# A change to a kernel

A Trainium2 kernel in Tile. Each change is traced through the code before it is run; then its result is given, and at the end why.

## The inputs

The reference program's inputs, by name, type and shape:

~~~text
L0_attn_hidden_states: float32 [8, 256, 128]
L0_attn_Wq: float32 [256, 128]
L0_attn_Wk: float32 [256, 128]
L0_attn_Wv: float32 [1024, 128]
L0_attn_Wo: float32 [128, 1024]
L0_attn_g_weight: float32 [64]
L0_ffn_gate_w: float32 [2, 128]
L0_ffn_w1: float32 [2, 128, 512]
L0_ffn_b1: float32 [2, 512]
L0_ffn_w2: float32 [2, 512, 128]
L0_ffn_b2: float32 [2, 128]
L0_ffn_sw1: float32 [128, 512]
L0_ffn_sb1: float32 [512]
L0_ffn_sw2: float32 [512, 128]
L0_ffn_sb2: float32 [128]
L1_attn_W_qkv: float32 [128, 384]
L1_attn_W_o: float32 [128, 128]
L1_ffn_Wg: float32 [8, 128]
L1_ffn_W1: float32 [8, 256, 128]
L1_ffn_W2: float32 [8, 256, 128]
L1_ffn_W3: float32 [8, 128, 256]
~~~

## The kernel

This version passes the check below. Parts that the changes do not touch are left out, as marked.

~~~python
import math
from contextlib import ExitStack
import numpy as np
import concourse.bass as bass
import concourse.tile as tile
from concourse import mybir
from concourse.masks import make_identity
from concourse._compat import with_exitstack
F32 = mybir.dt.float32
BF16 = mybir.dt.bfloat16
I32 = mybir.dt.int32
AF = mybir.ActivationFunctionType
ALU = mybir.AluOpType
AX = mybir.AxisListType
P = 128
B, T, D = 8, 256, 128
NT = B * T // P
TG = 4
NG = NT // TG
GW = TG * P
NH = 16
FD = 16
HD = 64
DH = 8
HID = 512
E, F = 8, 256
NFC = E * F // P
SN = 2 * TG + E - 1
SW = D + 2
SC = 3 * P
NEG = -1e30
LN_EPS = 1e-5
RMS_EPS = 1e-5
HEADS = [8 * f + 2 * i + j for f in range(2) for j in range(2) for i in range(4)]
S_GW, S_WG, S_B1, S_G, S_M2, S_END = 0, 2, 10, 22, 23, 25
C_COS, C_SIN, C_M2, C_M4, C_TRI, C_TWO, C_SEL, C_ONE, C_LOW, C_FULL, C_TILE, C_DEST, C_END = 0, 256, 512, 514, 518, 582, 614, 742, 746, 748, 752, 767, 775
# ... lines 37 to 83 left out
):
    nc = tc.nc
    early = ExitStack()
    dram = ctx.enter_context(tc.tile_pool(name="dram", bufs=1, space=bass.MemoryType.DRAM))
    cpool = ctx.enter_context(tc.tile_pool(name="const", bufs=1))
    xpool = ctx.enter_context(tc.tile_pool(name="x", bufs=6))
    gpool = ctx.enter_context(tc.tile_pool(name="group", bufs=2))
    hpool = ctx.enter_context(tc.tile_pool(name="hidden", bufs=4))
    spool = ctx.enter_context(tc.tile_pool(name="stat", bufs=4))
    first = ExitStack()
    w0pool = first.enter_context(tc.tile_pool(name="first", bufs=1, side="right"))
    layer0 = ExitStack()
    wpool = layer0.enter_context(tc.tile_pool(name="work", bufs=3))
    lpool = layer0.enter_context(tc.tile_pool(name="layer0", bufs=2))
    ps_a = early.enter_context(tc.tile_pool(name="ps_a", bufs=2, space=bass.MemoryType.PSUM))
    ps_m = early.enter_context(tc.tile_pool(name="ps_m", bufs=2, space=bass.MemoryType.PSUM))
    def m_bank(name):
        return ps_m.tile([P, 512], F32, tag="m", name=name)
    turns = [m_bank, m_bank]
    def bank(name):
        f = turns.pop(0)
        turns.append(f)
        return f(name)
    def load(src, cols, name, eng, pool=cpool):
        t = pool.tile([src.shape[0], cols], F32, tag=name, name=name, bufs=1)
        eng.dma_start(t, src)
        return t
    def load_x(g):
        t = xpool.tile([P, TG, D], F32, tag="x", name=f"x0_{g}")
        nc.sync.dma_start(
            t, x[g * GW : (g + 1) * GW, :].rearrange("(t p) d -> p t d", p=P)
        )
        return t
    def load_xt(g):
        t = lpool.tile([P, GW], F32, tag="xt", name=f"xt_{g}", bufs=NG)
        nc.sync.dma_start(t, xt[:, g * GW : (g + 1) * GW])
        return t
    xts = {0: load_xt(0)}
    wqk_sb = load(wqk, 512, "wqk", nc.scalar, lpool)
    sml = load(small, S_END, "sml", nc.gpsimd)
    cst = load(consts, C_END, "cst", nc.gpsimd)
    wv_sb = load(wv, 1024, "wv", nc.scalar, lpool)
    wo_raw = hpool.tile([P, 8 * D], F32, tag="hid", name="wo_raw")
    nc.scalar.dma_start(wo_raw, wo)
    xs = {0: load_x(0)}
    for g in range(1, NG):
        xts[g] = load_xt(g)
        xs[g] = load_x(g)
    w1_sb = load(w1, 3 * HID, "w1", nc.sync, w0pool)
    w2_sb = load(w2, 3 * HID, "w2", nc.sync, w0pool)
    b2_sb = load(b2, D, "b2", nc.gpsimd)
    wqkv_sb = load(wqkv, 3 * D, "wqkv", nc.gpsimd)
    wsw_sb = load(wsw, 2 * D, "wsw", nc.gpsimd)
    wo1_sb = load(wo1, D, "wo1", nc.gpsimd)
    ident = cpool.tile([P, P], F32, tag="ident", name="ident")
    make_identity(nc, ident)
    ident_bf = cpool.tile([P, P], BF16, tag="ident_bf", name="ident_bf")
    nc.vector.tensor_copy(ident_bf, ident)
    def blocks(name, inside, outside, lower):
        t = wpool.tile([P, SC], F32, tag="at", name=name)
        nc.gpsimd.memset(t, inside)
        for c in (0, 256):
            nc.gpsimd.affine_select(
                out=t[:, c : c + P],
                in_=t[:, c : c + P],
                compare_op=ALU.is_ge,
                fill=outside,
                base=0,
                pattern=[[-1 if lower else 1, P]],
                channel_multiplier=1 if lower else -1,
            )
        return t
    causal = lpool.tile([P, 2 * P], F32, tag="causal", name="causal", bufs=1)
    c1 = blocks("c1", 1.0, 0.0, False)
    for a in range(2):
        nc.vector.tensor_copy(causal[:, a * P : (a + 1) * P], c1[:, 0:P])
    neg = blocks("neg", 0.0, NEG, True)
    mask = cpool.tile([P, 4 * P], BF16, tag="mask", name="mask")
    for j in range(4):
        nc.vector.tensor_copy(mask[:, j * P : (j + 1) * P], neg[:, 0:P])
    before = cpool.tile([P, P], BF16, tag="before", name="before")
    nc.gpsimd.memset(before, 1.0)
    nc.gpsimd.affine_select(
        out=before,
        in_=before,
        compare_op=ALU.is_ge,
        fill=0.0,
        base=-1,
        pattern=[[1, P]],
        channel_multiplier=-1,
    )
    ones_bf = cpool.tile([P, P], BF16, tag="ones_bf", name="ones_bf")
    nc.gpsimd.memset(ones_bf, 1.0)
    slots = [
        dram.tile([SN * P, SW if g == NG - 1 else D], F32, tag=f"slots{g}", name=f"slots{g}")
        for g in range(NG)
    ]
    answers = [
        dram.tile(
            [2 * GW if g == NG - 1 else SN * P, D], F32, tag=f"answers{g}", name=f"answers{g}"
        )
        for g in range(NG)
    ]
    empty = cpool.tile([P, SW], F32, tag="empty", name="empty")
    nc.gpsimd.memset(empty, 0.0)
    nc.gpsimd.memset(empty[:, D + 1 : D + 2], 1e6)
    def emptied():
        for t in slots:
            nc.sync.dma_start(
                t.rearrange("(t p) w -> p t w", p=P),
                empty[:, : t.shape[1]].unsqueeze(1).broadcast_to([P, SN, t.shape[1]]),
            )
    def column(name, value):
        t = cpool.tile([P, 1], F32, tag=name, name=name)
        nc.gpsimd.memset(t, value)
        return t
    eps_ln = column("eps_ln", LN_EPS)
    eps_rms = column("eps_rms", RMS_EPS)
    rt_half = column("rt_half", math.sqrt(0.5))
    wo_sb = lpool.tile([P, 8, D], F32, tag="wo", name="wo_sb", bufs=1)
# ... lines 204 to 206 left out
    ones3 = cpool.tile([3, 1], F32, tag="ones3", name="ones3")
    nc.gpsimd.memset(ones3, 1.0)
    b2col = cpool.tile([P, 1], F32, tag="b2col", name="b2col")
    gcol = cpool.tile([P, 1], F32, tag="gcol", name="gcol")
    gdiff = cpool.tile([P, P], F32, tag="gdiff", name="gdiff")
    def network_constants():
        pb = bank("pb")
        nc.tensor.matmul(pb[:, 0:1], b2_sb, ones3, start=True, stop=True)
        nc.vector.tensor_copy(b2col, pb[:, 0:1])
        nc.vector.tensor_sub(gcol, sml[:, S_GW : S_GW + 1], sml[:, S_GW + 1 : S_GW + 2])
        nc.vector.tensor_copy(gdiff, gcol.broadcast_to([P, P]))
    def transposed(src, name, eng, pbank=None, dst=None):
        pt = (pbank or bank)(f"pt_{name}")
        for t in range(TG):
            nc.tensor.transpose(pt[:, t * P : (t + 1) * P], src[:, t, :], ident)
        if dst is None:
            dst = gpool.tile([P, GW], F32, tag="xT", name=f"xT_{name}")
        if eng is nc.scalar:
            nc.scalar.copy(dst, pt)
        else:
            nc.vector.tensor_copy(dst, pt)
        return dst
    def layernorm(r, name, y=None):
        return scaled_rows(r, name, spreads(r, name), y)
    def spreads(r, name):
        n = r.shape[1]
        mv = spool.tile([P, n, 2], F32, tag="mv", name=f"mv_{name}")
        for t in range(n):
            st = spool.tile([P, 6], F32, tag="bn", name=f"bn_{name}_{t}")
            nc.vector.bn_stats(st, r[:, t, :])
            nc.vector.bn_aggr(mv[:, t, :], st)
        sd = spool.tile([P, n], F32, tag="sd", name=f"sd_{name}")
        nc.scalar.activation(sd, mv[:, :, 1], AF.Sqrt, bias=eps_ln)
        rs = spool.tile([P, n], F32, tag="rs", name=f"rs_{name}")
        nc.vector.reciprocal(rs, sd)
        return mv, rs
    def scaled_rows(r, name, spread, y=None):
        mv, rs = spread
        n = r.shape[1]
        if y is None:
            y = xpool.tile([P, n, D], F32, tag="x", name=f"x_{name}")
        for t in range(n):
            nc.vector.tensor_scalar(
                y[:, t, :],
                r[:, t, :],
                mv[:, t, 0:1],
                rs[:, t : t + 1],
                ALU.subtract,
                ALU.mult,
            )
        return y
    SQ_SCALE = 0.25 * math.sqrt(0.5)
    def attention0():
        two = cst[:, C_TWO : C_TWO + 32]
        sel = cst[:, C_SEL : C_SEL + P]
        xsum = spool.tile([P, B], F32, tag="xsum", name="xsum", bufs=1)
        vsum = spool.tile([P, 8, B], F32, tag="vsum", name="vsum", bufs=1)
        rsT = [
            lpool.tile([P, 512], F32, tag=f"rsT{i}", name=f"rsT{i}", bufs=1) for i in range(2)
# ... lines 266 to 269 left out
        def project(g):
            xT = xts[g]
            qTs[g] = lpool.tile([P, 2, GW], F32, tag="qT", name=f"qT_{g}")
            kTs[g] = gpool.tile([P, 4, GW], F32, tag="kT", name=f"kT_{g}")
            vs[g] = [
                hpool.tile([P, 2, NH * HD], F32, tag="hid", name=f"v_{g}_{s}") for s in range(2)
            ]
            def queries(f):
                pq = bank(f"pq_{g}_{f}")
                nc.tensor.matmul(
                    pq, wqk_sb[:, f * P : (f + 1) * P], xT, start=True, stop=True
                )
                nc.scalar.copy(qTs[g][:, f, :], pq)
            def keys(f):
                pk = bank(f"pk_{g}_{f}")
                nc.tensor.matmul(
                    pk, wqk_sb[:, (2 + f) * P : (3 + f) * P], xT, start=True, stop=True
                )
                for j in range(2):
                    nc.vector.tensor_scalar_mul(
                        kTs[g][:, 2 * f + j, :], pk, sml[:, S_M2 + j : S_M2 + j + 1]
                    )
            def values(t, hf):
                pv = bank(f"pv_{g}_{t}_{hf}")
                w = slice(hf * 512, (hf + 1) * 512)
                nc.tensor.matmul(
                    pv, xT[:, t * P : (t + 1) * P], wv_sb[:, w], start=True, stop=True
                )
                nc.scalar.copy(vs[g][t // 2][:, t % 2, w], pv)
# ... lines 299 to 302 left out
            return out
        def sums():
            for g in range(NG):
                nc.vector.tensor_reduce(
# ... lines 307 to 323 left out
        def scores(n):
# ... lines 325 to 327 left out
            ps = ps_q.tile([P, 4, 512], F32, tag="q", name=f"s_{n}")
# ... lines 329 to 345 left out
            at = wpool.tile([P, 4, SC], F32, tag="at", name=f"at_{n}")
# ... lines 347 to 356 left out
        def attend0(n):
            b, s = n // 4, n % 4
            at, v = ats.pop(n), vs[b // 2][b % 2]
            py = ps_a.tile([P, 2, 2, P], F32, tag="a", name=f"py_{n}")
# ... lines 361 to 382 left out
            y = lpool.tile([P, 2, 2, P], F32, tag="y", name=f"y_{n}", bufs=15)
# ... lines 384 to 389 left out
            y2 = lpool.tile([P, 512], F32, tag="y2", name=f"y2_{n}", bufs=4)
# ... lines 391 to 393 left out
        def norms(b):
# ... lines 395 to 399 left out
            st = lpool.tile([P, 512], F32, tag="st", name=f"st_{b}", bufs=1)
            nc.vector.transpose(st, pm)
            sd = spool.tile([P, 16, 2], F32, tag="sdr", name=f"sdr_{b}")
# ... lines 403 to 411 left out
            rs = lpool.tile([P, 512], F32, tag="rs", name=f"rs_{b}", bufs=1)
            nc.vector.transpose(rs, rt)
            rs0[b] = rs
        def spread(b):
            rows = dram.tile([2, 4, 512], F32, tag="norms", name=f"nr_{b}", bufs=2)
            t = lpool.tile([P, 4, 512], F32, tag="bc", name=f"bc_{b}")
            for j in range(2):
                nc.sync.dma_start(rows[j], rs0[b][j:P:32, :])
            for j in range(2):
                nc.sync.dma_start(
                    t[j * HD : (j + 1) * HD], rows[j : j + 1].broadcast_to([HD, 4, 512])
                )
            for s in range(4):
                rs0[b, s] = t[:, s, :]
        def scaled(b, s):
            if b == B - 1:
                pb = bank(f"pbc_{b}{s}")
                r = slice(32 * s, 32 * s + 32)
                nc.tensor.matmul(pb, sel[r, :], rs0[b][r, :], start=True, stop=True)
            else:
                pb = rs0[b, s]
            yn = ys.pop(4 * b + s)
            nc.vector.tensor_mul(yn, yn, pb)
            ys[b, s] = yn.rearrange("p (c t) -> p c t", c=2)
        def outputs(b, q):
# ... lines 437 to 448 left out
            if t == 0:
                rs0["r", g] = gpool.tile([P, TG, D], F32, tag="r", name=f"r0_{g}")
# ... lines 451 to 454 left out
        def drain():
            both = lpool.tile([P, 2, GW], F32, tag="qT", name="x01_0")
            at = {"x0T": both[:, 0, :], "x1T": both[:, 1, :]}
            def buf(name, _):
                if name in at:
                    return at[name]
                return lpool.tile([P, GW], F32, tag="xt", name=f"h_{_}", bufs=NG)
            def f_bank(name):
                return ps_f.tile([P, 512], F32, tag="f", name=name)
            return ffn0(0, buf, f_bank, f_bank, lambda n: n % 2)
# ... lines 465 to 470 left out
        for n in range(n_steps + 8):
# ... lines 472 to 479 left out
            if n == n_steps:
                q_pool.close()
                ps_f = f_pool.enter_context(
                    tc.tile_pool(name="ps_f", bufs=4, space=bass.MemoryType.PSUM)
# ... lines 484 to 517 left out
    def ffn0(g, buf, pbank, obank, even):
        got, hq = {}, {}
        def turn():
            got["x"] = transposed(xs[g], f"f{g}", nc.scalar)
        def split():
            pd = bank(f"pd_{g}")
            nc.tensor.matmul(pd, gdiff, got["x"], start=True, stop=True)
            got[0] = buf("x0T", g)
            nc.vector.scalar_tensor_tensor(
                got[0], pd, 0.0, got["x"], ALU.is_ge, ALU.mult
            )
            got[1] = buf("x1T", g)
            nc.gpsimd.tensor_sub(got[1], got["x"], got[0])
        def up(n):
            k = (8 + n) % 12
            ph = pbank(f"ph_{g}_{n}")
            nc.tensor.matmul(
                ph,
                w1_sb[:, k * P : (k + 1) * P],
                got[("x", 0, 1)[n // 4]],
                start=True,
                stop=True,
            )
            h = hq[n] = buf("hq", f"{g}_{n}")
            bias = sml[:, S_B1 + k : S_B1 + k + 1]
            if even(n):
                nc.scalar.activation(h, ph, AF.Relu, bias=bias)
            else:
                nc.vector.tensor_scalar(h, ph, bias, 0.0, ALU.add, ALU.max)
        def down(n):
            k = (8 + n) % 12
            if n == 0:
                got["o"] = obank(f"pf_{g}")
            nc.tensor.matmul(
                got["o"],
                w2_sb[:, k * P : (k + 1) * P],
                hq.pop(n),
                start=(n == 0),
                stop=(n == 11),
            )
        def back():
            got["y"] = buf("hq", f"{g}_y")
            nc.scalar.activation(got["y"], got["o"], AF.Identity, bias=b2col)
        def ended():
            pt = pbank(f"pb_{g}")
            for t in range(TG):
                w = slice(t * P, (t + 1) * P)
                nc.tensor.transpose(pt[:, w], got["y"][:, w], ident)
            r = got["r"] = gpool.tile([P, TG, D], F32, tag="r", name=f"r1_{g}")
            nc.vector.tensor_add(r, pt.rearrange("p (t d) -> p t d", t=TG), xs[g])
            got["s"] = spreads(r, f"f{g}")
        def normed():
            xs[g] = scaled_rows(got["r"], f"f{g}", got["s"])
        out = [(turn,), (split,), (up, 0), (up, 1)]
        for n in range(2, 12):
            out += [(up, n), (down, n - 2)]
        return out + [(down, 10), (down, 11), (back,), (ended,), (normed,)]
    def in_line(lists):
        out = lists[0][:4]
        for i, pieces in enumerate(lists):
            body, ends = pieces[4:-2], pieces[-2:]
            if i + 1 < len(lists):
                after = lists[i + 1]
                body = body[:-4] + after[0:1] + body[-4:] + after[1:3]
                ends = ends[:1] + after[3:4] + ends[1:]
            out += body + ends
        return out
    def mid(name, g):
        return midpool.tile(
            [P, GW], F32, tag=name, name=f"{name}_{g}", bufs=3 if name == "hq" else 1
        )
    def o_bank(name):
        return ps_o.tile([P, 512], F32, tag="o", name=name)
    def a_bank(name):
        return ps_a.tile([P, 2, T], F32, tag="a", name=name).rearrange("p a t -> p (a t)")
    def q_banks(name):
        return ps_q.tile([P, 2, 512], F32, tag="q", name=name)
    def mid_done():
        nonlocal mpool
        mid_pools.close()
        first.close()
        mpool = ctx.enter_context(tc.tile_pool(name="layer2", bufs=2, side="right", reuse_waits="tile"))
        turns.append(o_bank)
    slot, later = [0], None
    slot_is, shares = {}, {}
    def second_half():
        fixed, queue = {}, []
        def at(s, *piece):
            fixed.setdefault(s, []).append(piece)
        nonlocal later
        later = at
        qms, prs, aug, ysb, yTs, pas, state, rs = {}, {}, {}, {}, {}, {}, {}, {}
        low, high = cst[:, C_LOW : C_LOW + 1], cst[:, C_LOW + 1 : C_LOW + 2]
        maxima = [
            lpool.tile([P, 2, P], F32, tag=f"mx{i}", name=f"mx{i}", bufs=1) for i in range(2)
        ]
        for t in maxima:
            nc.gpsimd.memset(t, 0.0)
        vaug = []
        for i in range(2):
            t = lpool.tile([P, TG, NH, 32], F32, tag=f"vaug{i}", name=f"vaug{i}", bufs=1)
            nc.gpsimd.memset(t, 1.0)
            vaug.append(t)
        rows = [slice(32 * i, 32 * i + 32) for i in range(4)]
        def pairs(name):
            return [
                ps_q.tile([P, 2, 512], F32, tag="q", name=f"{name}_{h}") for h in range(2)
            ]
        def inputs(g):
            rot = {}
            def turn():
                rot["x"] = transposed(xs[g], f"b{g}", nc.scalar)
                qT = lpool.tile([P, 2, GW], F32, tag="rq", name=f"rq_{g}")
                kT = gpool.tile([P, 4, GW], F32, tag="kT", name=f"kr_{g}")
                state[g] = qT, kT, vaug[g % 2]
            def rotated(n, part):
# ... lines 634 to 638 left out
                t = lpool.tile([P, 2, T], F32, tag="part", name=f"part_{g}_{n}{part}")
                nc.vector.scalar_tensor_tensor(
                    t,
                    pq.rearrange("p (s t) -> p s t", s=2),
                    1.0 / math.sqrt(DH) if n == 0 else 1.0,
                    cst[:, tab : tab + T].unsqueeze(1).broadcast_to([P, 2, T]),
                    ALU.mult,
                    ALU.mult,
                )
                rot[n, part] = t
                if part == 1:
                    full = lpool.tile([P, GW], F32, tag="rk", name=f"rk_{g}_{n}", bufs=1)
                    nc.gpsimd.tensor_add(
                        full.rearrange("p (s t) -> p s t", s=2), rot[n, 0], rot[n, 1]
                    )
                    rot[n] = full
            def masked(n):
                qT, kT, _ = state[g]
                if n == 0:
                    for j, rows_kept in enumerate((high, low)):
                        nc.scalar.activation(qT[:, j, :], rot[0], AF.Copy, scale=rows_kept)
                else:
                    for j in range(4):
                        nc.scalar.activation(
                            kT[:, j, :],
                            rot[1],
                            AF.Identity,
                            scale=cst[:, C_M4 + j : C_M4 + j + 1],
                            bias=cst[:, C_ONE + j : C_ONE + j + 1],
                        )
            def values():
                pv = bank(f"pw_{g}")
                for t in range(TG):
# ... lines 672 to 677 left out
                    )
                nc.scalar.copy(
                    vaug[g % 2][:, :, :, 0:DH].rearrange("p t h d -> p (t h) d"),
                    pv.rearrange("p (n d) -> p n d", d=DH),
# ... lines 682 to 738 left out
        def turn_maxima(b):
# ... lines 740 to 743 left out
            qms[b] = lpool.tile([P, 2, T], F32, tag="qm", name=f"qm_{b}")
# ... lines 745 to 753 left out
        def weights(b, part):
# ... lines 755 to 771 left out
            pr = hpool.tile([P, 4, 512], F32, tag="hid", name=f"pr_{b}{part}")
# ... lines 773 to 787 left out
        def attend1(b, j):
            va = state[b // 2][2]
            t, jp, jj = 2 * (b % 2), j // 2, j % 2
            if jj == 0:
                pas[b] = ps_a.tile([P, 2, T], F32, tag="a", name=f"pa_{b}{jp}")
# ... lines 793 to 804 left out
            if j == 0:
                ysb[b] = lpool.tile([P, 4, T], F32, tag="ya", name=f"ya_{b}", bufs=1)
            if jj == 1:
                nc.scalar.copy(ysb[b][:, 2 * jp : 2 * jp + 2, :], pa)
        def turned(b, q):
# ... lines 810 to 815 left out
            den = spool.tile([P, NH, 1], F32, tag="den", name=f"den_{b}{q}")
            nc.vector.reciprocal(den, heads[:, :, DH : DH + 1])
            if q == 0:
                aug[b] = lpool.tile([P, 2, D], F32, tag="y1", name=f"y1_{b}")
# ... lines 820 to 824 left out
        def back1(b):
            y = aug.pop(b)
            pt = bank(f"pyu_{b}")
            for q in range(2):
                nc.tensor.transpose(pt[:, q * P : (q + 1) * P], y[:, q, :], ident)
            yTs[b] = lpool.tile([P, T], F32, tag="y1T", name=f"y1T_{b}")
            nc.scalar.copy(yTs[b], pt[:, :T])
        def ended1(b):
# ... lines 833 to 843 left out
            if s == 0:
                rs[g] = gpool.tile([P, TG, D], F32, tag="r", name=f"r2_{g}")
# ... lines 846 to 852 left out
        def normed1(g, spread):
            pay = None
            if g == NG - 1:
                pay = [
                    route.tile([P, TG, SW], F32, tag=f"pay{r}", name=f"pay{g}{r}", bufs=1)
                    for r in range(2)
                ]
                xs[g] = scaled_rows(rs[g], f"b{g}", spread, pay[0][:, :, 0:D])
                nc.scalar.copy(pay[1][:, :, 0:D], xs[g])
            else:
                xs[g] = scaled_rows(rs[g], f"b{g}", spread)
            routed(g, pay, 12 * g + 22)
        nets = {}
        def routed(g, pay, s):
            turn, scores, chances, count, places = gates(g, xs[g], pay)
            def placed():
                slot_is[g], nets[g] = places()
            late = g == NG - 1
            for i, piece in zip((1, 2, 3, 4, 5) if late else (2, 3, 4, 5, 7), (turn, scores, count, placed, chances)):
                at(s + i, piece)
            for t in range(TG):
                at(s + (6 + t // 2 if late else 8 + t), sent, g, pay, t)
            at(s + (9 if late else 12), begun, g)
        def sent(g, pay, t):
            for r in range(2):
                i = nc.gpsimd.indirect_dma_start(
                    out=slots[g],
                    out_offset=bass.IndirectOffsetOnAxis(
                        ap=slot_is[g][:, t, r : r + 1], axis=0
                    ),
                    in_=pay[r][:, t, :] if pay else xs[g][:, t, :],
                    in_offset=None,
                )
                apart(i, f"slots{g}")
        def begun(g):
            queue.extend(networks(g, nets[g]))
# ... lines 889 to 899 left out
        while s < 6 * B or fixed or queue:
# ... lines 901 to 925 left out
            while n > 0 and queue:
                f, *a = queue.pop(0)
                n -= f(*a) is not False
            if 1 <= k <= 4 and 0 <= b - 1 < B:
                attend1(b - 1, k - 1)
            s += 1
    def gates(g, x3, pay):
        got = {}
        def turn():
            dst = route.tile([P, GW], F32, tag="gT", name=f"gT_{g}", bufs=1)
            got["xT"] = transposed(x3, f"g{g}", nc.scalar, dst=dst)
        def scores():
            pg = bank(f"pe_{g}")
            for t in range(TG):
                nc.tensor.matmul(
                    pg[:, E * t : E * (t + 1)],
                    got["xT"][:, t * P : (t + 1) * P],
                    sml[:, S_WG : S_WG + E],
                    start=True,
                    stop=True,
                )
            got["ranks"] = ranks(g, pg)
        def count():
            got["counts"] = counts(g, got["ranks"][2])
        return (
            turn,
            scores,
            lambda: chances(g, *got["ranks"], pay),
            count,
            lambda: places(g, got["counts"], got["ranks"][3]),
        )
    def ranks(g, pg):
        s = spool.tile([P, TG, E], F32, tag="gs", name=f"gs_{g}")
# ... lines 959 to 962 left out
        gt = spool.tile(shape, F32, tag="gt", name=f"gt_{g}", bufs=1)
        nc.vector.tensor_tensor(gt, other, own, ALU.is_gt)
        ge = spool.tile(shape, F32, tag="ge", name=f"ge_{g}", bufs=1)
        nc.vector.tensor_tensor(ge, other, own, ALU.is_ge)
        ge_f = ge.rearrange("p t a b -> p t (a b)")
        nc.vector.tensor_mul(
            ge_f,
            ge_f,
            cst[:, C_TRI : C_TRI + E * E].unsqueeze(1).broadcast_to([P, TG, E * E]),
        )
        nc.vector.tensor_max(gt, gt, ge)
        rank = spool.tile([P, TG, E], F32, tag="rank", name=f"rank_{g}")
        nc.vector.tensor_reduce(rank, gt, AX.X, ALU.add)
        chosen = route.tile([P, TG + 1, E], BF16, tag="chosen", name=f"chosen_{g}")
        nc.gpsimd.memset(chosen[:, TG, :], 0.0)
        nc.vector.tensor_single_scalar(chosen[:, 0:TG, :], rank, 2.0, op=ALU.is_lt)
        ranked = route.tile([P, TG, 2, E], F32, tag="ranked", name=f"ranked_{g}")
# ... lines 980 to 982 left out
    def chances(g, s, rank, chosen, ranked, pay):
        top = spool.tile([P, TG, 1], F32, tag="top", name=f"top_{g}")
        nc.vector.tensor_reduce(top, s, AX.X, ALU.max)
        nc.vector.tensor_sub(s, s, top.broadcast_to([P, TG, E]))
        ex = spool.tile([P, TG, E], F32, tag="ex", name=f"ex_{g}")
        nc.scalar.activation(ex, s, AF.Exp)
        num = spool.tile([P, TG, E], F32, tag="num", name=f"num_{g}")
        nc.vector.scalar_tensor_tensor(num, rank, 2.0, ex, ALU.is_lt, ALU.mult)
        den = spool.tile([P, TG, 1], F32, tag="gden", name=f"gden_{g}")
        nc.vector.tensor_reduce(den, num, AX.X, ALU.add)
        rec = spool.tile([P, TG, 1], F32, tag="grec", name=f"grec_{g}")
        nc.vector.reciprocal(rec, den)
        gt = spool.tile([P, TG, E], F32, tag="gate", name=f"gate_{g}")
        nc.vector.tensor_mul(gt, num, rec.broadcast_to([P, TG, E]))
        w = spool.tile([P, TG, 2, E], F32, tag="gw", name=f"gw_{g}")
        nc.vector.tensor_mul(w, ranked, gt.unsqueeze(2).broadcast_to([P, TG, 2, E]))
        if pay is None:
            shares[g] = spool.tile([P, TG, 2], F32, tag="share", name=f"share_{g}")
            nc.vector.tensor_reduce(shares[g], w, AX.X, ALU.add)
            return
        for n in range(2):
            nc.vector.tensor_reduce(pay[n][:, :, D : D + 1], w[:, :, n, :], AX.X, ALU.add)
            nc.vector.tensor_copy(
                pay[n][:, :, D + 1], cst[:, C_DEST + n : C_DEST + 2 * TG : 2]
            )
    def counts(g, chosen):
        n = TG
        pc = bank(f"pc1_{g}")
        pcv = pc[:, : E * (n + 1)].rearrange("p (t e) -> p t e", e=E)
        nc.tensor.matmul(
            pc[:, : E * (n + 1)],
            before,
            chosen.rearrange("p t e -> p (t e)"),
            start=True,
            stop=False,
        )
        for t in range(n):
            nc.tensor.matmul(
                pcv[:, t + 1 :, :],
                ones_bf,
                chosen[:, t : t + 1, :].broadcast_to([P, n - t, E]),
                start=False,
                stop=(t == n - 1),
            )
        cnt = spool.tile([P, n + 1, E], F32, tag="cnt", name=f"cnt_{g}", bufs=1)
        nc.vector.tensor_copy(cnt, pcv)
        return cnt
    def places(g, cnt, ranked):
        n = TG
        q = spool.tile([P, E, n], F32, tag="cq", name=f"cq_{g}", bufs=1)
        nc.vector.tensor_tensor(
            q,
            cnt[:, n, :].unsqueeze(2).broadcast_to([P, E, n]),
            cst[:, C_FULL : C_FULL + n].unsqueeze(1).broadcast_to([P, E, n]),
            ALU.is_gt,
        )
        tiles = spool.tile([P, E], F32, tag="tiles", name=f"tiles_{g}", bufs=1)
        nc.vector.tensor_reduce(tiles, q, AX.X, ALU.add)
        w = spool.tile([P, E, E], F32, tag="cw", name=f"cw_{g}", bufs=1)
        nc.vector.tensor_tensor(
            w,
            tiles.unsqueeze(1).broadcast_to([P, E, E]),
            cst[:, C_TRI : C_TRI + E * E].rearrange("p (a b) -> p a b", a=E),
            ALU.mult,
        )
        base = spool.tile([P, E], F32, tag="base", name=f"base_{g}", bufs=1)
        nc.vector.tensor_reduce(base, w, AX.X, ALU.add)
        place = spool.tile([P, n, E], F32, tag="place", name=f"place_{g}", bufs=1)
        nc.vector.scalar_tensor_tensor(
            place,
            base.unsqueeze(1).broadcast_to([P, n, E]),
            float(P),
            cnt[:, 0:n, :],
            ALU.mult,
            ALU.add,
        )
        pick2 = spool.tile([P, n, 2, E], F32, tag="pick2", name=f"pick2_{g}", bufs=1)
        nc.vector.tensor_tensor(
            pick2, ranked, place.unsqueeze(2).broadcast_to([P, n, 2, E]), ALU.mult
        )
        slot = spool.tile([P, n, 2], F32, tag="slot", name=f"slot_{g}", bufs=1)
        nc.vector.tensor_reduce(slot, pick2, AX.X, ALU.add)
        slot_i = spool.tile([P, n, 2], I32, tag="slot_i", name=f"slot_i_{g}", bufs=4)
        nc.vector.tensor_copy(slot_i, slot)
        nc.vector.tensor_add(base, base, tiles)
        u = spool.tile([P, SN, E], F32, tag="cu", name=f"cu_{g}", bufs=1)
        nc.vector.tensor_tensor(
            u,
            base.unsqueeze(1).broadcast_to([P, SN, E]),
            cst[:, C_TILE : C_TILE + SN].unsqueeze(2).broadcast_to([P, SN, E]),
            ALU.is_le,
        )
        nets = spool.tile([P, SN], F32, tag="nets", name=f"nets_{g}", bufs=1)
        nc.vector.tensor_reduce(nets, u, AX.X, ALU.add)
        nets_i = spool.tile([P, SN], I32, tag="nets_i", name=f"nets_i_{g}", bufs=3)
        nc.vector.tensor_scalar_min(nets_i, nets, float(E - 1))
        return slot_i, nets_i
    def apart(i, group):
        tc.declare_no_dep(i.ins, group=group, reason="each row is written once")
        tc.add_to_no_dep_group(group, i.ins)
    ahead = {"rows": [], "weights": []}
    fetched, spent = {"rows": 0, "weights": 0}, {"rows": 0, "weights": 0}
    def fetch(what, used=0):
        spent[what] += used
        while ahead[what] and fetched[what] - spent[what] < {"rows": 2, "weights": 4}[what]:
            f, *a = ahead[what].pop(0)
            f(*a)
            fetched[what] += 1
    def networks(g, nets_i):
        xg, xT, we, hT, di, gs = {}, {}, {}, {}, {}, {}
        n_chunks = -(-SN // TG)
        n_pairs = -(-SN // 2)
        last = g == NG - 1
        width = SW if last else D
        def net(i, engine):
            return nc.values_load(
                nets_i[0:1, i : i + 1],
                engines=[engine],
                min_val=0,
                max_val=E - 1,
                skip_runtime_bounds_check_because="a count of at most 8, and no more than 7",
            )
        def rows(c):
            k = min(TG, SN - c * TG)
            xg[c] = mpool.tile([P, TG, width], F32, tag="xg", name=f"xg_{g}{c}", bufs=3)
            nc.sync.dma_start(
                xg[c][:, :k, :],
                slots[g][c * GW : c * GW + k * P, :].rearrange("(t p) w -> p t w", p=P),
            )
        def weights(i):
            we[i] = mpool.tile([P, 2 * F], F32, tag="we", name=f"we_{g}{i}", bufs=5)
            nc.sync.dma_start(
                we[i],
                e12.rearrange("(e p) f -> e p f", p=P)[
                    bass.ds(net(i, mybir.EngineType.SP), 1)
                ].rearrange("e p f -> p (e f)"),
            )
        def turn_in(c):
            k = min(TG, SN - c * TG)
            pt = bank(f"px_{g}{c}")
            for t in range(k):
                nc.tensor.transpose(pt[:, t * P : (t + 1) * P], xg[c][:, t, 0:D], ident)
            xT[c] = mpool.tile([P, GW], F32, tag="xTs", name=f"xTs_{g}{c}")
            if slot[0] % 2 == 0 and slot[0] < LATE:
                nc.scalar.copy(xT[c][:, : k * P], pt[:, : k * P])
            else:
                nc.vector.tensor_copy(xT[c][:, : k * P], pt[:, : k * P])
            if last:
                gs[c] = spool.tile([P, TG], F32, tag="gs4", name=f"gs4_{g}{c}")
                nc.gpsimd.tensor_copy(gs[c][:, :k], xg[c][:, :k, D])
                di[c] = spool.tile([P, TG], I32, tag="di", name=f"di_{g}{c}")
                nc.gpsimd.tensor_copy(di[c][:, :k], xg[c][:, :k, D + 1])
            fetch("rows", 1)
        def up(i):
            m, a = divmod(i, 2)
            if i not in we:
                return False
            late = slot[0] >= LATE
            n = 2 if late and a == 0 and i + 1 < SN else 1
            ph = q_banks(f"pg_{g}{i}") if late else bank(f"pg_{g}{i}").unsqueeze(1)
            for b in range(n):
                x = xT[i // TG][:, (i % TG + b) * P : (i % TG + b + 1) * P]
                w = we.pop(i + b)
                for c in range(4):
                    cw = slice(c * P, (c + 1) * P)
                    nc.tensor.matmul(ph[:, b, cw], w[:, cw], x, start=True, stop=True)
            if a == 0:
                hT[m] = mpool.tile([P, 2, F], F32, tag="hT", name=f"hT_{g}{m}", bufs=3)
            h = hT[m][:, a : a + n, :]
            sl = mpool.tile([P, 2, F], F32, tag="sl", name=f"sg_{g}{i}")[:, :n, :]
            if late:
                nc.scalar.activation(sl, ph[:, :n, 0:F], AF.Silu)
                nc.vector.tensor_mul(h, ph[:, :n, F : 2 * F], sl)
            else:
                nc.scalar.activation(sl, ph[:, :n, 0:F], AF.Tanh, scale=0.5)
                nc.vector.scalar_tensor_tensor(sl, sl, 1.0, ph[:, :n, 0:F], ALU.add, ALU.mult)
                nc.vector.scalar_tensor_tensor(
                    h, sl, 0.5, ph[:, :n, F : 2 * F], ALU.mult, ALU.mult
                )
            fetch("weights", n)
        def down(m):
            k = min(2, SN - 2 * m)
            po = bank(f"pd1_{g}{m}")
            yg = mpool.tile([P, 2, D], F32, tag="yg", name=f"yg_{g}{m}", bufs=6)
            for a in range(k):
                net_i = net(2 * m + a, mybir.EngineType.PE)
                for c in range(2):
                    nc.tensor.matmul(
                        po[:, a * P : (a + 1) * P],
                        hT[m][:, a, c * P : (c + 1) * P],
                        e3_sb[:, bass.ds(net_i, 1), c * D : (c + 1) * D].rearrange(
                            "p e d -> p (e d)"
                        ),
                        start=(c == 0),
                        stop=(c == 1),
                    )
            if not last:
                nc.scalar.copy(
                    yg[:, :k, :], po[:, : k * P].rearrange("p (a d) -> p a d", a=k)
                )
                nc.sync.dma_start(
                    answers[g][2 * m * P : (2 * m + k) * P, :].rearrange(
                        "(a p) d -> p a d", p=P
                    ),
                    yg[:, :k, :],
                )
            for a in range(k if last else 0):
                c, t = divmod(2 * m + a, TG)
                gt = gs[c][:, t : t + 1]
                if a == 0:
                    nc.vector.tensor_scalar_mul(yg[:, a, :], po[:, a * P : (a + 1) * P], gt)
                else:
                    nc.scalar.activation(
                        yg[:, a, :], po[:, a * P : (a + 1) * P], AF.Copy, scale=gt
                    )
                j = nc.gpsimd.indirect_dma_start(
                    out=answers[g],
                    out_offset=bass.IndirectOffsetOnAxis(ap=di[c][:, t : t + 1], axis=0),
                    in_=yg[:, a, :],
                    in_offset=None,
                    bounds_check=2 * GW - 1,
                    oob_is_err=False,
                )
                apart(j, f"answers{g}")
            if m == n_pairs - 1:
                joined(g)
        ahead["rows"] += [(rows, c) for c in range(n_chunks)]
        ahead["weights"] += [(weights, i) for i in range(SN)]
        fetch("rows")
        fetch("weights")
        out = [(turn_in, 0)]
        for m in range(n_pairs + 2):
            for i in (2 * m, 2 * m + 1):
                if i < SN:
                    out.append((up, i))
                if i == 2 * m and m % 2 == 0 and m // 2 + 1 < n_chunks:
                    out.append((turn_in, m // 2 + 1))
            if m - 2 >= 0:
                out.append((down, m - 2))
        return out
    def joined(g):
        got = {}
        def begin():
            got["y"] = mpool.tile([P, TG, 2, D], F32, tag="yb", name=f"yb_{g}")
        def gathered(t):
            for r in range(2):
                nc.gpsimd.indirect_dma_start(
                    out=got["y"][:, t, r, :],
                    out_offset=None,
                    in_=answers[g],
                    in_offset=bass.IndirectOffsetOnAxis(
                        ap=slot_is[g][:, t, r : r + 1], axis=0
                    ),
                )
        def summed(t):
            y, z = got["y"][:, t, 0, :], got["y"][:, t, 1, :]
            nc.vector.scalar_tensor_tensor(
                y, y, shares[g][:, t, 0:1], xs[g][:, t, :], ALU.mult, ALU.add
            )
            nc.vector.scalar_tensor_tensor(y, z, shares[g][:, t, 1:2], y, ALU.mult, ALU.add)
        def loaded():
            a = answers[g].rearrange("(t p r) d -> p t r d", t=TG, r=2)
            for t in range(TG):
                nc.sync.dma_start(got["y"][:, t], a[:, t])
        def added(ts):
            r, y = got["y"][:, ts, 0, :], got["y"][:, ts, 1, :]
            nc.vector.tensor_add(r, r, y)
            nc.vector.tensor_add(r, r, xs[g][:, ts, :])
        def spread(ts):
            got["s", ts.start] = spreads(got["y"][:, ts, 0, :], f"o{g}{ts.start}")
        def stored(ts):
            y = scaled_rows(
                got["y"][:, ts, 0, :], f"o{g}", got["s", ts.start], got["y"][:, ts, 1, :]
            )
            nc.sync.dma_start(
                out[g * GW + ts.start * P : g * GW + ts.stop * P, :].rearrange(
                    "(t p) d -> p t d", p=P
                ),
                y,
            )
        s, every = slot[0], slice(0, TG)
        if g == NG - 1:
            later(s + 1, begin)
            later(s + 1, loaded)
            for h in range(2):
                for f in (added, spread, stored):
                    later(s + 1, f, slice(2 * h, 2 * h + 2))
        elif s < LATE:
            later(s + 3, begin)
            for t in range(TG):
                later(s + 3 + t, gathered, t)
                later(s + 5 + t, summed, t)
            later(s + 9, spread, every)
            later(s + 11, stored, every)
        else:
            later(s + 1, begin)
            for t in range(TG):
                later(s + 1, gathered, t)
                later(s + 2, summed, t)
            later(s + 2, spread, every)
            later(s + 3, stored, every)
    q_pool, f_pool = ExitStack(), ExitStack()
    ps_q = q_pool.enter_context(tc.tile_pool(name="ps_q", bufs=1, space=bass.MemoryType.PSUM))
    with (
        layer0,
# ... lines 1288 to 1295 left out
    route = ctx.enter_context(tc.tile_pool(name="route", bufs=3, reuse_waits="tile"))
    e3_sb = load(e3, E * F, "e3", nc.sync, route).rearrange("p (e d) -> p e d", e=E)
    lpool = ctx.enter_context(tc.tile_pool(name="layer1", bufs=2, reuse_waits="tile"))
    midpool = mid_pools.enter_context(tc.tile_pool(name="mid", bufs=1, side="right", reuse_waits="tile"))
    ps_q = ctx.enter_context(tc.tile_pool(name="ps_q", bufs=2, space=bass.MemoryType.PSUM, reuse_waits="tile"))
    ps_a = ctx.enter_context(tc.tile_pool(name="ps_a", bufs=1, space=bass.MemoryType.PSUM, reuse_waits="tile"))
    ps_m = ctx.enter_context(tc.tile_pool(name="ps_m", bufs=2, space=bass.MemoryType.PSUM, reuse_waits="tile"))
    ps_o = ctx.enter_context(tc.tile_pool(name="ps_o", bufs=1, space=bass.MemoryType.PSUM, reuse_waits="tile"))
    mpool = None
    FREE, LATE, LAST = 24, 6 * (B + 1), 6 * (B + 1) + 14
    with tc.manual_schedule(
        engines={mybir.EngineType.PE}
    ):
        second_half()
_ORDER = [
# ... lines 1311 to 1326 left out
def laid_out(i):
    def chunks(w, n):
        return w.reshape(n, P, -1).transpose(1, 0, 2).reshape(P, -1)
    order = np.array(
        [128 * n + 32 * a + 8 * ((j - 1) % 4) + d for n in range(2) for a in range(4) for j in range(4) for d in range(DH)]
    )
    w1 = np.concatenate([i["L0_ffn_w1"], i["L0_ffn_sw1"][None]])
    w2 = np.concatenate([i["L0_ffn_w2"], i["L0_ffn_sw2"][None]])
    b1 = np.concatenate([i["L0_ffn_b1"], i["L0_ffn_sb1"][None]])
    qkv = i["L1_attn_W_qkv"]
    return {
# ... lines 1338 to 1342 left out
        "small": np.concatenate(
            [
# ... lines 1345 to 1347 left out
                np.tile(i["L0_attn_g_weight"], 2)[:, None],
# ... lines 1349 to 1351 left out
        ),
        "b2": np.concatenate([i["L0_ffn_b2"], i["L0_ffn_sb2"][None]]),
        "w1": w1.transpose(1, 0, 2).reshape(P, -1),
        "w2": chunks(w2.reshape(12 * P, D), 12),
# ... lines 1356 to 1364 left out
def kernel(**inputs):
    import concourse.bacc as bacc
    from concourse.bass_utils import run_bass_kernel_spmd
    given = laid_out({k: np.asarray(v) for k, v in inputs.items()})
    nc = bacc.Bacc("TRN2", target_bir_lowering=False, num_devices=1)
    arrays, args = {}, []
    for name in _ORDER:
        a = np.ascontiguousarray(given[name])
        arrays[f"in_{name}"] = a
        args.append(
            nc.dram_tensor(
                f"in_{name}", a.shape, mybir.dt.from_np(a.dtype), kind="ExternalInput"
            ).ap()
        )
    args.append(nc.dram_tensor("out_0", (B * T, D), F32, kind="ExternalOutput").ap())
# ... lines 1380 to 1384 left out
~~~

## The check

Each version is built for the chip and then run in the instruction-level simulator with its race detector on. The run must end, and the outputs must be finite and agree with the reference within bounds. A version can fail by a data race, a semaphore race, a deadlock, NaN or inf, wrong values, a read of memory that it has not written, or a refusal by the build. The simulator fills memory that was never written with NaN and refuses most reads of bytes that still belong to an earlier tile. Tile gives a tile its slot at its first write; tiles of one tag take their slots in the order in which the code first writes them, while other ready work may be reordered; a deadlock over slots is found when the kernel is built.

## Change 1, to the kernel above

~~~diff
--- before.py
+++ after.py
@@ -179,10 +179,8 @@
         for g in range(NG)
     ]
     answers = [
-        dram.tile(
-            [2 * GW if g == NG - 1 else SN * P, D], F32, tag=f"answers{g}", name=f"answers{g}"
-        )
-        for g in range(NG)
+        dram.tile([SN * P, D], F32, tag=f"answers{g}", name=f"answers{g}")
+        for g in range(NG - 1)
     ]
     empty = cpool.tile([P, SW], F32, tag="empty", name="empty")
     nc.gpsimd.memset(empty, 0.0)
@@ -593,10 +591,18 @@
     def q_banks(name):
         return ps_q.tile([P, 2, 512], F32, tag="q", name=name)
     def mid_done():
-        nonlocal mpool
+        nonlocal mpool, evens
         mid_pools.close()
         first.close()
         mpool = ctx.enter_context(tc.tile_pool(name="layer2", bufs=2, side="right", reuse_waits="tile"))
+        evens = mpool.tile([P, GW], F32, tag="evens", name="evens", bufs=1)
+        nc.gpsimd.iota(
+            evens,
+            [[2, GW]],
+            base=0,
+            channel_multiplier=0,
+            allow_small_or_imprecise_dtypes=True,
+        )
         turns.append(o_bank)
     slot, later = [0], None
     slot_is, shares = {}, {}
@@ -1003,7 +1009,7 @@
         for n in range(2):
             nc.vector.tensor_reduce(pay[n][:, :, D : D + 1], w[:, :, n, :], AX.X, ALU.add)
             nc.vector.tensor_copy(
-                pay[n][:, :, D + 1], cst[:, C_DEST + n : C_DEST + 2 * TG : 2]
+                pay[n][:, :, D + 1], cst[:, C_DEST : C_DEST + 2 * TG : 2]
             )
     def counts(g, chosen):
         n = TG
@@ -1089,7 +1095,7 @@
             f(*a)
             fetched[what] += 1
     def networks(g, nets_i):
-        xg, xT, we, hT, di, gs = {}, {}, {}, {}, {}, {}
+        xg, xT, we, hT, ygs, ohs, gd = {}, {}, {}, {}, {}, {}, {}
         n_chunks = -(-SN // TG)
         n_pairs = -(-SN // 2)
         last = g == NG - 1
@@ -1128,10 +1134,8 @@
             else:
                 nc.vector.tensor_copy(xT[c][:, : k * P], pt[:, : k * P])
             if last:
-                gs[c] = spool.tile([P, TG], F32, tag="gs4", name=f"gs4_{g}{c}")
-                nc.gpsimd.tensor_copy(gs[c][:, :k], xg[c][:, :k, D])
-                di[c] = spool.tile([P, TG], I32, tag="di", name=f"di_{g}{c}")
-                nc.gpsimd.tensor_copy(di[c][:, :k], xg[c][:, :k, D + 1])
+                gd[c] = spool.tile([P, TG, 2], F32, tag="gd", name=f"gd_{g}{c}")
+                nc.gpsimd.tensor_copy(gd[c][:, :k, :], xg[c][:, :k, D : D + 2])
             fetch("rows", 1)
         def up(i):
             m, a = divmod(i, 2)
@@ -1176,36 +1180,49 @@
                         start=(c == 0),
                         stop=(c == 1),
                     )
-            if not last:
-                nc.scalar.copy(
-                    yg[:, :k, :], po[:, : k * P].rearrange("p (a d) -> p a d", a=k)
-                )
-                nc.sync.dma_start(
-                    answers[g][2 * m * P : (2 * m + k) * P, :].rearrange(
-                        "(a p) d -> p a d", p=P
-                    ),
-                    yg[:, :k, :],
-                )
-            for a in range(k if last else 0):
-                c, t = divmod(2 * m + a, TG)
-                gt = gs[c][:, t : t + 1]
-                if a == 0:
-                    nc.vector.tensor_scalar_mul(yg[:, a, :], po[:, a * P : (a + 1) * P], gt)
+            po = po[:, : k * P].rearrange("p (a d) -> p a d", a=k)
+            if last:
+                matched(m)
+                if m % 2 == 0:
+                    nc.scalar.copy(yg[:, :k, :], po)
                 else:
-                    nc.scalar.activation(
-                        yg[:, a, :], po[:, a * P : (a + 1) * P], AF.Copy, scale=gt
-                    )
-                j = nc.gpsimd.indirect_dma_start(
-                    out=answers[g],
-                    out_offset=bass.IndirectOffsetOnAxis(ap=di[c][:, t : t + 1], axis=0),
-                    in_=yg[:, a, :],
-                    in_offset=None,
-                    bounds_check=2 * GW - 1,
-                    oob_is_err=False,
-                )
-                apart(j, f"answers{g}")
+                    nc.vector.tensor_copy(yg[:, :k, :], po)
+                ygs[m] = yg
+                return
+            nc.scalar.copy(yg[:, :k, :], po)
+            nc.sync.dma_start(
+                answers[g][2 * m * P : (2 * m + k) * P, :].rearrange("(a p) d -> p a d", p=P),
+                yg[:, :k, :],
+            )
             if m == n_pairs - 1:
                 joined(g)
+        def matched(m):
+            for i in range(2 * m, min(2 * m + 2, SN)):
+                c, t = divmod(i, TG)
+                oh = mpool.tile([P, GW], F32, tag="oh", name=f"oh_{g}{i}", bufs=6)
+                nc.gpsimd.tensor_scalar(
+                    oh, evens, gd[c][:, t, 1:2], gd[c][:, t, 0:1], ALU.is_equal, ALU.mult
+                )
+                ohs[i] = oh
+        def placed_back(m):
+            if m == 0:
+                turns.remove(o_bank)
+                ohs["sum"] = o_bank(f"py_{g}")
+            yg = ygs.pop(m)
+            for a in range(min(2, SN - 2 * m)):
+                i = 2 * m + a
+                oh = ohs.pop(i)
+                for t in range(TG):
+                    w = slice(t * P, (t + 1) * P)
+                    nc.tensor.matmul(
+                        ohs["sum"][:, w],
+                        oh[:, w],
+                        yg[:, a, :],
+                        start=(i == 0 and t == 0),
+                        stop=(i == SN - 1 and t == TG - 1),
+                    )
+            if m == n_pairs - 1:
+                ended2(g, ohs["sum"])
         ahead["rows"] += [(rows, c) for c in range(n_chunks)]
         ahead["weights"] += [(weights, i) for i in range(SN)]
         fetch("rows")
@@ -1219,7 +1236,9 @@
                     out.append((turn_in, m // 2 + 1))
             if m - 2 >= 0:
                 out.append((down, m - 2))
-        return out
+            if last and m - 3 >= 0:
+                out.append((placed_back, m - 3))
+        return out + ([(placed_back, n_pairs - 1)] if last else [])
     def joined(g):
         got = {}
         def begin():
@@ -1240,14 +1259,6 @@
                 y, y, shares[g][:, t, 0:1], xs[g][:, t, :], ALU.mult, ALU.add
             )
             nc.vector.scalar_tensor_tensor(y, z, shares[g][:, t, 1:2], y, ALU.mult, ALU.add)
-        def loaded():
-            a = answers[g].rearrange("(t p r) d -> p t r d", t=TG, r=2)
-            for t in range(TG):
-                nc.sync.dma_start(got["y"][:, t], a[:, t])
-        def added(ts):
-            r, y = got["y"][:, ts, 0, :], got["y"][:, ts, 1, :]
-            nc.vector.tensor_add(r, r, y)
-            nc.vector.tensor_add(r, r, xs[g][:, ts, :])
         def spread(ts):
             got["s", ts.start] = spreads(got["y"][:, ts, 0, :], f"o{g}{ts.start}")
         def stored(ts):
@@ -1261,13 +1272,7 @@
                 y,
             )
         s, every = slot[0], slice(0, TG)
-        if g == NG - 1:
-            later(s + 1, begin)
-            later(s + 1, loaded)
-            for h in range(2):
-                for f in (added, spread, stored):
-                    later(s + 1, f, slice(2 * h, 2 * h + 2))
-        elif s < LATE:
+        if s < LATE:
             later(s + 3, begin)
             for t in range(TG):
                 later(s + 3 + t, gathered, t)
@@ -1281,6 +1286,22 @@
                 later(s + 2, summed, t)
             later(s + 2, spread, every)
             later(s + 3, stored, every)
+    def ended2(g, sums):
+        r = gpool.tile([P, TG, D], F32, tag="r", name=f"r2_{g}")
+        for h in range(2):
+            ts = slice(2 * h, 2 * h + 2)
+            nc.vector.tensor_add(
+                r[:, ts, :],
+                sums[:, h * 2 * P : (h + 1) * 2 * P].rearrange("p (t d) -> p t d", t=2),
+                xs[g][:, ts, :],
+            )
+            y = scaled_rows(r[:, ts, :], f"o{g}{h}", spreads(r[:, ts, :], f"o{g}{h}"), r[:, ts, :])
+            nc.sync.dma_start(
+                out[g * GW + h * 2 * P : g * GW + (h + 1) * 2 * P, :].rearrange(
+                    "(t p) d -> p t d", p=P
+                ),
+                y,
+            )
     q_pool, f_pool = ExitStack(), ExitStack()
     ps_q = q_pool.enter_context(tc.tile_pool(name="ps_q", bufs=1, space=bass.MemoryType.PSUM))
     with (
@@ -1301,7 +1322,7 @@
     ps_a = ctx.enter_context(tc.tile_pool(name="ps_a", bufs=1, space=bass.MemoryType.PSUM, reuse_waits="tile"))
     ps_m = ctx.enter_context(tc.tile_pool(name="ps_m", bufs=2, space=bass.MemoryType.PSUM, reuse_waits="tile"))
     ps_o = ctx.enter_context(tc.tile_pool(name="ps_o", bufs=1, space=bass.MemoryType.PSUM, reuse_waits="tile"))
-    mpool = None
+    mpool = evens = None
     FREE, LATE, LAST = 24, 6 * (B + 1), 6 * (B + 1) + 14
     with tc.manual_schedule(
         engines={mybir.EngineType.PE}
~~~

### Trace

1. Hunks, in the diff's order.
 - `answers`: DRAM list of three [SN*P, D] tensors, none for the last group.
 - `mid_done`: adds `evens` [P, 512] F32 in `mpool`, bufs=1, filled by a GpSimd iota.
 - `chances`: destination column taken from `C_DEST : C_DEST + 8 : 2` for both n.
 - `networks`/`turn_in`: `gs4` and `di` replaced by `gd` [P, TG, 2] in `spool`.
 - `down`: last group copies plain products to `yg`, stores `ygs[m]`, returns; its indirect scatters are gone. `matched` writes `oh` (tag "oh", bufs=6, 2048 B); `placed_back` accumulates in the `ps_o` bank.
 - Piece order: `placed_back(m-3)` after `down(m-2)`, one more at the end.
 - `joined`: last-group path gone. `ended2`: sums, norm, two stores, using tag "r".
 - `mpool = evens = None`.

2. `answers` has indices 0 to 2. Who still reads `answers[3]`? In `down`, `return` precedes the store and the `joined(g)` call when `last`. `gathered` sits in `joined`. No printed use with g=3 is left.

3. `evens` binding. `nonlocal mpool, evens` needs a binding in the enclosing function, which `mpool = evens = None` gives. `networks` reads it after `mid_done`, because it also needs `mpool`. The iota pattern `[[2, GW]]` gives 0, 2, ..., 1022 on each partition, the same on all with multiplier 0. These are exact in fp32, and GpSimd writes SBUF, which is legal.

4. Do the destination values match? `shape_constants` is left out. The old `loaded` view was `(t p r)` with r=2, so column 2t+n must hold 2(128t+p)+n. The step-2 slice from `C_DEST` has 4 elements and picks 2(128t+p), equal to 2j for j=128t+p. Both copies of a token name the same j, which is what an addition wants. The output `pay[n][:, :, D + 1]` is [P, 4], matching.

5. Padding rows. `empty` has 0 in columns 0 to D and 1e6 in D+1. For such a slot `is_equal` gives 0, times gate 0. The row's x is 0, so its network output is finite (zero), and 0*0 adds nothing. No NaN enters from unused slot tiles, as `emptied` covers all SN tiles; the line calling it is unseen and unchanged.

6. `gd`: chunks 0..3, k = 4, 4, 4, 3. `gd[c][:, :k, :]` is written; `matched` reads tile i: i=0 is (0,0), i=7 is (1,3), i=14 is (3,2), inside k=3. Does `matched(m)` follow `turn_in(c)`? `turn_in(1)` is at m=0, `turn_in(2)` at m=2, `turn_in(3)` at m=4; `down(6)` with tiles 12 and 13 is at m=8. bufs=4 holds all chunks. The pointer scalars `gd[c][:, t, 1:2]` and `0:1` are [P,1], both fp32, in SBUF with `evens` and `oh`, so no PSUM operand reaches GpSimd. The GpSimd producer of `gd` gets its semaphore from the framework.

7. Slot pressure of `oh` and `yg`. Loop m=2: `down(0)` makes oh0, oh1. m=3: `down(1)` makes oh2, oh3, then `placed_back(0)` consumes two. m=4: oh4, oh5, then `placed_back(1)`. At most four are live against six. The end: m=9 has `down(7)` with i=14 only, `placed_back(6)`, then `placed_back(7)`. `n_pairs`=8, so 0..7 are each placed once. `yg` also has two live of six. No PE instruction in manual order needs an `oh` whose slot waits on a later PE instruction.

8. PSUM bank. `turns.remove(o_bank)`: the list rotates but always holds one `o_bank` after `mid_done`; `bank` pops and appends before calling it. After removal no `o_bank` entry remains. Could `py_3` wait for ever on ps_o, bufs=1? Its previous tile is an earlier `bank()` tile whose reader is already traced: the latest candidates are po of `down(0)` or `down(1)`, copied in the same piece, or a `turn_in` bank, also evacuated within its piece. Later calls never ask for tag "o", so nothing waits on the sum. Banks: ps_q 4, ps_a 1, ps_m 2, ps_o 1, eight in all.

9. Accumulation. i=0, t=0 has start=True: the Trainium skill's PSUM page says this clears the bits of the whole 2 KiB bank over the quadrants written; M=128 covers all four. i=0, t=1: bits in columns 128..255 clear, so it overwrites; t=2, 3 likewise. i=1, t=0: bits set, adds. i=14, t=3: adds, stop. No other start enters this bank, since no bank tile shares it. A single clear is therefore right; a start at each t would have cleared the bits of columns already written, to which i=1 and later must still add.

10. Orientation. lhsT=`oh[:, w]` is [slot, token], rhs=`yg[:, a, :]` is [slot, D]; the result is [token, D] at columns w. Gate times answer, summed over both experts, is the required value. For m=7 only a=0 is read, and `yg[:, :1, :]` is written. `po` is rearranged to [P, k, D] after the matmuls that slice it, and both copies match in shape.

11. `ended2`. `sums` columns h*256..h*256+255 as (t d) with t=2 match ts. Could the first half's VectorE read race matmul i=14, t=3 in the same bank? All 60 matmuls are traced before the add, and same-bank accesses of one tensor by two engines are serialized. One PSUM input per add, `xs[3]` in SBUF. `spreads` gets n=2; `scaled_rows` writes in place elementwise at identical addresses. The store of half 0 reads ts 0:2 while half 1 writes 2:4, disjoint.

12. Tag "r", bufs=2: the new tile follows `r2_3` of `ended1` and takes `r2_2`'s slot, whose readers are long traced. The names `r2_3` and `py_3` repeat; the default of naming a loop tile by its variable repeats names too, so slots go by tag.

13. Waits gone with removed blocks: the scatters into `answers[3]` and its reload. Data now goes yg to PE to PSUM, all tracked tiles. `apart` on slots stays, and rows still load after the scatters as earlier.

14. Space in the second phase, bytes per partition: const 10368, x 12288, group 24576, hidden 32768, stat about 9728, route 15456, printed layer1 tags 45056, sum 150240. layer2: xg 6240, we 10240, xTs 4096, hT 6144, sl 4096, yg 6144, yb 8192, evens 2048, oh 12288, sum 59488. Total 209728 against about 212,800, leaving about 3,100. This is close, with unseen tiles possible in left-out lines. The first phase bounds part: const to stat 89728, work 18432, layer0 91136, first 12288, sum 211584, and that fits, so unseen const and stat tiles take at most about 1,250. That leaves at least 1856 for unseen layer1 and route tiles. The printed lines show no overflow, but the margin cannot be closed completely.

15. Weighing. No fault follows from printed lines. The riskiest new access is the four-column-range accumulation under one start, closed by `start=(i == 0 and t == 0)` in a bank that `turns.remove(o_bank)` reserves. The remaining doubt is SBUF space from `bufs=6` on "oh". The version is expected to pass; a build refusal for space is the second candidate.

Verdict before the run: it passes the check (chance of passing: 81 in 100).

### Result

The version passed the check. It also gave the right result on a Trainium2 chip.

## Why change 1 passed

A near version deadlocked:

~~~text
DeadlockException: Deadlock detected!
Tile oh_323_5342 (needed by I-5343, InstTensorScalarPtr from kernel.py::1200) is waiting for a slot of tag 'oh' of pool 'layer2' (bufs=7); all of that tag's slots are held by oh_310_5273, oh_311_5275, oh_312_5277, oh_313_5279, oh_320_5336, oh_321_5338, oh_322_5340.
Tile pd1_33_5476 (needed by I-5481, InstMatmult from kernel.py::1173) is waiting for a slot of tag 'o' of pool 'ps_o' (bufs=1); all of that tag's slots are held by py_3_5393.
If the tiles on a line above must be live at the same time, raise bufs= for their tag or give some of them another tag.
  line 1402, in kernel: with tile.TileContext(nc) as tc:
~~~

From that version to this one (the hunks that bear on the fault; 2 others are left out):

~~~diff
--- before.py
+++ after.py
@@ -1135,5 +1135,6 @@
                 nc.vector.tensor_copy(xT[c][:, : k * P], pt[:, : k * P])
             if last:
-                matched(c)
+                gd[c] = spool.tile([P, TG, 2], F32, tag="gd", name=f"gd_{g}{c}")
+                nc.gpsimd.tensor_copy(gd[c][:, :k, :], xg[c][:, :k, D : D + 2])
             fetch("rows", 1)
         def up(i):
@@ -1182,4 +1183,5 @@
             po = po[:, : k * P].rearrange("p (a d) -> p a d", a=k)
             if last:
+                matched(m)
                 if m % 2 == 0:
                     nc.scalar.copy(yg[:, :k, :], po)
@@ -1195,18 +1197,15 @@
             if m == n_pairs - 1:
                 joined(g)
-        def matched(c):
-            for t in range(min(TG, SN - c * TG)):
-                oh = mpool.tile([P, GW], F32, tag="oh", name=f"oh_{g}{c}{t}", bufs=7)
+        def matched(m):
+            for i in range(2 * m, min(2 * m + 2, SN)):
+                c, t = divmod(i, TG)
+                oh = mpool.tile([P, GW], F32, tag="oh", name=f"oh_{g}{i}", bufs=6)
                 nc.gpsimd.tensor_scalar(
-                    oh,
-                    evens,
-                    xg[c][:, t, D + 1 : D + 2],
-                    xg[c][:, t, D : D + 1],
-                    ALU.is_equal,
-                    ALU.mult,
-                )
-                ohs[c * TG + t] = oh
+                    oh, evens, gd[c][:, t, 1:2], gd[c][:, t, 0:1], ALU.is_equal, ALU.mult
+                )
+                ohs[i] = oh
         def placed_back(m):
             if m == 0:
+                turns.remove(o_bank)
                 ohs["sum"] = o_bank(f"py_{g}")
             yg = ygs.pop(m)
~~~

The easiest place to break was the long-lived sum tile `py_3` in the one-slot pool `ps_o`. `placed_back` takes it at m == 0, and it is free only after the adds in `ended2`, behind `placed_back(7)`. PE keeps code order. `bank` rotates through `turns`, so any later `bank` call that drew `o_bank` would wait for work behind it on the same queue. `turns.remove(o_bank)` prevents this.

The near version lacks that line. Its message shows it: `pd1_33_5476`, needed by I-5481, waits for tag 'o', held by `py_3_5393`. `down(3)` stands before `placed_back(2)`, so the sum cannot finish.

The `oh_323_5342` line follows: all seven slots are held by chunk 1 and three tiles of chunk 2. The oldest, `oh_310_5273`, is released by `placed_back(2)`, behind I-5481. Whether seven slots would have sufficed with the bank cured is not run; likely yes. Now `matched(m)` in `down` makes two tiles per pair, and at most four are live against `bufs=6`; `gd` keeps gate and destination until then.

The original kernel also held a sum across pieces: in `ffn0`, `down` fills `got["o"]` from n == 0 to n == 11 and `back` reads it. That tile comes from `obank`, not from `bank`, and `o_bank` joins `turns` only in `mid_done`, which also closes the pool of `w1_sb` and `w2_sb`. The printed `bank` tiles are each evacuated in their own piece.

The deciding rule, slot release against PE order, comes from the code and the message.

The trace in hindsight. Step 8 decided it: it saw that `turns.remove(o_bank)` stops later requests for tag "o". Step 7 rightly recounted four live `oh` tiles against six. The recounted totals of step 14, 209728 and 211584 bytes against about 212,800, hold for the printed tiles; the unseen ones were left open, and the successful build settles that doubt. Step 4 rested on the left-out `shape_constants`, and step 5 on an unseen call of `emptied`; the matching results settle both. The second half of step 12, on repeated names, was a guess that the build bears out. Step 15 ranked the single start as the riskiest access, while the near run shows the bank's reservation was the tighter risk, though step 15 names that line too.

To carry over. When a change keeps a PSUM accumulator open across pieces of a fixed PE order, check that no PE instruction before its last matmul can draw a tile from the same one-slot tag, including through a rotating bank helper.
